# A change to a kernel

A Trainium2 kernel in raw Bass. Each change is traced through the code before it is run; then its result is given, and at the end why.

## The inputs

The reference program's inputs, by name, type and shape:

~~~text
L0_attn_x: float32 [8, 512, 128]
L0_attn_Wq: float32 [128, 128]
L0_attn_bq: float32 [128]
L0_attn_Wk: float32 [128, 128]
L0_attn_bk: float32 [128]
L0_attn_Wv: float32 [128, 128]
L0_attn_bv: float32 [128]
L0_attn_Wp: float32 [128, 128]
L0_attn_bp: float32 [128]
L0_attn_lambda_q1: float32 [8, 1, 8]
L0_attn_lambda_k1: float32 [8, 1, 8]
L0_attn_lambda_q2: float32 [8, 1, 8]
L0_attn_lambda_k2: float32 [8, 1, 8]
L0_ffn_router_weight: float32 [8, 128]
L0_ffn_ff_pre_act_weight: float32 [8, 512, 128]
L0_ffn_gate_weight: float32 [8, 512, 128]
L0_ffn_ff_post_act_weight: float32 [8, 128, 512]
L1_attn_W_K: float32 [16, 64, 128]
L1_attn_W_Q: float32 [16, 64, 128]
L1_attn_W_V: float32 [16, 64, 128]
L1_attn_W_O: float32 [128, 1024]
L1_ffn_router_w: float32 [128, 8]
L1_ffn_router_bias: float32 []
L1_ffn_gate_w: float32 [8, 128, 64]
L1_ffn_up_w: float32 [8, 128, 64]
L1_ffn_down_w: float32 [8, 64, 128]
L1_ffn_s_gate_w: float32 [128, 256]
L1_ffn_s_up_w: float32 [128, 256]
L1_ffn_s_down_w: float32 [256, 128]
~~~

## The kernel

This version passes the check below. Parts that the changes do not touch are left out, as marked.

~~~python
from collections import Counter
import numpy as np
import concourse.bass as bass
from concourse import mybir
from concourse.alu_op_type import AluOpType as ALU
F32 = mybir.dt.float32
F32R = mybir.dt.float32r
BF16 = mybir.dt.bfloat16
I32 = mybir.dt.int32
U32 = mybir.dt.uint32
ACT = mybir.ActivationFunctionType
AX = mybir.AxisListType
NB = 8
NT = 32
# ... lines 15 to 36 stand in the diff
NEG = -1e10
NG = 4 * NB
AR1_AT = 16512
NPT = 8
NWS = 4
NEO = 4
NGR = 4
# ... lines 44 to 53 left out
    def wait_ge(self, sem, value):
        if value > self.seen.get(sem.name, 0):
            self.e.wait_ge(sem, value)
            self.seen[sem.name] = value
class Signal:
    def __init__(self, nc, name, marks, step=1):
        self.sem = nc.alloc_semaphore(name)
# ... lines 61 to 65 left out
    def inc(self, *mark):
        assert self.marks[self.n] == mark, (self.sem.name, self.marks[self.n], mark)
        self.n += 1
        return self.sem, self.step
    def at(self, *mark):
        return self.sem, self.value[mark]
class Chain:
    def __init__(self, nc, name):
        self.sem = nc.alloc_semaphore(name)
        self.n = 0
    def inc(self):
        self.n += 1
        return self.sem, 1
    def last(self):
        return self.sem, self.n
class Load:
    def __init__(self, nc, name):
        self.sem = nc.alloc_semaphore(name)
        self.n = 0
    def inc(self):
        self.n += 1
        return self.sem, 16
    def at(self, n):
        return self.sem, 16 * n
def schedule():
# ... lines 91 to 101 left out
    def add(kind, *key):
        units.append((kind, key))
        for k in EMPTIED.get(kind, ()):
            units.append((k, key))
# ... lines 106 to 126 left out
    def list_rows(b):
# ... lines 128 to 133 left out
        yield
        fill("number", b)
# ... lines 136 to 142 stand in the diff
            add(kind, h)
            yield
# ... lines 145 to 157 left out
    def behind(b, at):
# ... lines 159 to 177 left out
        if b > 0:
# ... lines 179 to 181 left out
                add("scale", "r", p, at - 8)
            if at == 13:
# ... lines 184 to 191 stand in the diff
                        add(kind, n // 2)
            if at == 14:
# ... lines 194 to 200 left out
        if at in (9, 13):
# ... lines 202 to 265 left out
    def last_batch():
# ... lines 267 to 274 left out
        yield from route(NB - 1)
        now["chosen"] = True
        while now["half"] == 0:
            yield
# ... lines 279 to 291 stand in the diff
        for a in range(4):
            add("wqk", a)
# ... lines 294 to 331 left out
    def returned(b):
        if b != 1:
            yield from fetched(b)
        for _ in range(6 if b > 1 else 0):
            yield
        for t in range(4):
            add("combine", b, t)
            yield
            if b > 1 and t == 1:
                yield
                yield
    def prep1(b):
        add("ln", "c", b)
        yield
        add("apply", "c", b)
        yield
# ... lines 348 to 354 stand in the diff
            yield
        yield from fetched(1)
    side = [last_batch(), last_lists()]
    def beside_pass():
        for part in side:
# ... lines 360 to 366 stand in the diff
            side = [begin()]
        now["rows"] = PASSES[p][1]
        add("hidden", p, 0)
        add("hidden", p, 1)
        now["half"] = 0
        beside_pass()
        if p + 1 < NP_:
            add("xturn", p + 1)
# ... lines 375 to 382 stand in the diff
            add("rows", p + 3)
            add("weights", p + 3)
    add("outward", NP_ - 1)
# ... lines 386 to 505 left out
def program(nc, T, out):
# ... lines 507 to 511 left out
    PE, DVE, ACTE, POOL, SP = (Engine(e) for e in (nc.tensor, nc.vector, nc.scalar, nc.gpsimd, nc.sync))
    V, S, G, M, Q = nc.vector, nc.scalar, nc.gpsimd, nc.tensor, nc.sync
    def sb(name, shape, dt=F32):
        return nc.alloc_sbuf_tensor(name, shape, dt)
    def dram(name, shape, dt=F32):
        return nc.dram_tensor(name, shape, dt, kind="Internal").ap()
    def whole(t):
        return t[tuple(slice(None) for _ in t.shape)]
    ar1 = sb("ar1", [128, 16384])
# ... lines 521 to 530 left out
    identr = nc.alloc_sbuf_tensor("identr", [128, 128], F32R)
    identf = identr[:, :].bitcast(F32)
    onesf = sb("onesf", [128, 128])
# ... lines 534 to 536 left out
    w0 = sb("w0", [128, 4, 128])
# ... lines 538 to 547 left out
    bank = [nc.alloc_psum_tensor(f"bank{i}", [128, 512], F32) for i in range(4)]
# ... lines 549 to 570 stand in the diff
    idx = [sb(f"idx{n}", [128, NT], U32) for n in range(2)]
    widx = [sb(f"widx{h}", [128, COLS[h]], U32) for h in range(2)]
    ridx = [sb(f"ridx{h}", [128, COLS[h]], U32) for h in range(2)]
    segm = sb("segm", [128, 256])
    xsT = sb("xsT", [128, 512])
    zrow = sb("zrow", [128, 512])
    wv1, wo1 = sb("wv1", [128, 1024]), sb("wo1", [128, 8, 128])
    gw1, uw1, dw1 = sb("gw1", [128, 768]), sb("uw1", [128, 768]), sb("dw1", [128, 6, 128])
# ... lines 579 to 586 stand in the diff
    def zero_rows(i, a):
# ... lines 588 to 614 left out
    gat = [[ar2[:, 6656 + 256 * i + 128 * n:6784 + 256 * i + 128 * n] for n in range(2)] for i in range(NGR)]
    wqk = [res[:, :], oT[:, :]] + [att[i][:, :, :].rearrange("p t d -> p (t d)") for i in range(2)]
# ... lines 617 to 632 left out
    def B4(b):
        return slice(4 * b, 4 * b + 4)
# ... lines 635 to 642 left out
    c_pe, c_dve, c_act, c_pool = (Chain(nc, n) for n in ("own_pe", "own_dve", "own_act", "own_pool"))
    BY_ACT = ("turn", "shift", "at", "rturn", "place", "turn1", "rturn1", "gturn")
    BY_DVE = ("q", "k", "v", "lam", "fin", "op", "logits", "table", "hit", "more", "tied", "heads", "op1", "down")
# ... lines 646 to 662 left out
    s_mdve = Signal(nc, "misc_by_dve", [m for m in misc_uses if m[0] in BY_DVE or (m[0] == "v1" and m[3] == 0)])
# ... lines 664 to 674 left out
    s_seg = Signal(nc, "segments", [("seg",)])
# ... lines 676 to 705 left out
    s_tab = Signal(nc, "table", of("rows_of"))
# ... lines 707 to 735 left out
    s_aw = Signal(nc, "gate_weighed", [k for k in of("gate") if k[1] < 4])
    s_down = Signal(nc, "down", [k for k in of("down") if k[0] % 2 == 0])
    s_y = Signal(nc, "down_added", s_down.marks)
    a_x = [Load(nc, f"a_x{b}") for b in range(NB)]
    a_w0, a_rt, a_cst, a_w1, a_wqk, a_zr = (Load(nc, f"a_{n}") for n in ("w0", "rt", "cst", "w1", "wqk", "zr"))
    a_zq, a_st0 = Load(nc, "a_zq"), Load(nc, "a_st_first")
    a_dq, a_dk, a_dm, a_st, a_st_late, a_ones, a_ms = (
        [Load(nc, f"a_{n}{i}") for i in range(2)] for n in ("dq", "dk", "dm", "st", "st_late", "ones", "ms"))
    a_eo = [Load(nc, f"a_eo{i}") for i in range(NEO)]
    a_zero = [Load(nc, f"a_zero{b}") for b in range(NB)]
    a_sc = [Load(nc, f"a_sc{i}") for i in range(3)]
    a_wx, a_xe, a_ga = ([Load(nc, f"a_{n}{i}") for i in range(NWS)] for n in ("wx", "xe", "ga"))
    a_out = [Load(nc, f"a_out{b}") for b in range(NB)]
    a_gd = [Load(nc, f"a_gd{b}") for b in range(NB)]
    a_gw = [Load(nc, f"a_gw{i}") for i in range(2)]
    def sc_ring(b):
# ... lines 752 to 765 stand in the diff
        b = Gr // 4
# ... lines 767 to 787 left out
    def stored(n):
        return [a_eo[i].at((n - i + NEO - 1) // NEO) for i in range(NEO)]
# ... lines 790 to 797 left out
    def sync_program():
        def load(sem, dst, src):
            Q.dma_start(dst, src).then_inc(*sem.inc())
        def begin():
# ... lines 802 to 840 left out
        def k_rows(b):
# ... lines 842 to 848 left out
            for a in (0, 2):
                Q.dma_start(dk[i][:, 8 * a:8 * a + 8, :], qkp[1][:, 0, :]).then_inc(*a_dk[i].inc())
            SP.wait_ge(*low_done("k", b))
            Q.dma_start(dk[i][:, 8:16, :], qkp[1][:, 1, :]).then_inc(*a_dk[i].inc())
        def shift(Gr):
            i = Gr % 2
            SP.wait_ge(*s_mact.at("shift", Gr))
            if Gr >= 2:
                SP.wait_ge(*a_ms[i].at(2 * (Gr // 2)))
            Q.dma_start(dm[i], mT[i]).then_inc(*a_dm[i].inc())
# ... lines 859 to 874 stand in the diff
            Q.dma_start(gd[b].rearrange("e (t n) -> t e n", t=4), gT[b % 2][:, :]).then_inc(*a_gd[b].inc())
        def gates_in(b):
            i = b % 2
            SP.wait_ge(*a_gd[b].at(1))
            if b < 2:
                SP.wait_ge(*s_v.at(8 * (NB - 1) - 1, 3))
            else:
                SP.wait_ge(*s_aw.at(b - 2, 3))
# ... lines 883 to 901 left out
    def tensor_program():
        def turned(src, use):
            PE.wait_ge(*misc_free(*use))
            PE.wait_ge(*s_id.at("identf"))
            for t, s in enumerate(src[:, 128 * t:128 * t + 128] for t in range(4)):
                ins = M.transpose(misc[:, 128 * t:128 * t + 128].bitcast(F32R), s, identr[:, :])
# ... lines 908 to 972 left out
        def at(b):
            PE.wait_ge(*s_diff.at(b))
            turned(att_r[b % 2], ("at", b))
        def op(b):
            PE.wait_ge(*s_mact.at("at", b))
            PE.wait_ge(*misc_free("op", b))
            for t in range(4):
                ins = M.matmul(misc[:, 128 * t:128 * t + 128], aT[:, 128 * t:128 * t + 128], w0[:, 3, :],
# ... lines 981 to 985 left out
        def logits(stage, b):
            if stage == "r":
                PE.wait_ge(*s_mact.at("rturn", b))
                PE.wait_ge(*a_rt.at(1))
                xT, w = xsT[:, :], rt0
            else:
                PE.wait_ge(*s_mact.at("rturn1", b))
                PE.wait_ge(*a_w1.at(7))
                xT, w = xT4[:, 512 * b:512 * b + 512], rt1
            PE.wait_ge(*misc_free("logits", stage, b))
            for t in range(4):
# ... lines 997 to 1004 stand in the diff
            PE.wait_ge(*misc_free("place", b))
            M.matmul(misc[:, 128:160], ustrict[:, :], flat(rsel, b), start=True, stop=False)
            M.matmul(misc[:, 128:160], onesf[:, :], ahead.rearrange("p t e -> p (t e)"), start=False,
                     stop=True).then_inc(*s_full.inc("place", b))
# ... lines 1009 to 1015 stand in the diff
            PE.wait_ge(*rows_in_of(p))
# ... lines 1017 to 1020 left out
            for t in range(w // 128):
                ins = M.transpose(row_bank[:, 128 * t:128 * t + 128].bitcast(F32R), xe_r[p % NWS][:, t, :],
# ... lines 1023 to 1037 left out
        def outward(p):
            i, w = p % 2, PASSES[p][1]
            W = wx[p % NWS][:, 2, :].rearrange("p (f d) -> p f d", f=4)
# ... lines 1041 to 1045 left out
            for t in range(w // 128):
                for f in range(4):
                    ins = M.matmul(po[i][:, 128 * t:128 * t + 128], hT[i][f][:, 128 * t:128 * t + 128], W[:, f, :],
# ... lines 1049 to 1196 left out
    def scalar_program():
# ... lines 1198 to 1223 left out
        def scale(stage, b, half):
# ... lines 1225 to 1233 left out
            for t in (2 * half, 2 * half + 1):
                ins = S.activation(dst[:, t, :], x[:, 4 * b + t, :], ACT.Identity, bias=nm[:, t:t + 1],
                                   scale=rstd[:, t:t + 1])
            if half:
                ins.then_inc(*s_norm_a.inc(stage, b))
        def lam_():
            ACTE.wait_ge(*c_dve_lam)
            S.activation(lamw[:, 20:22], lamw[:, 18:20], ACT.Exp).then_inc(*s_lam.inc("act"))
        def zero(i):
            ACTE.wait_ge(*s_id.at("zrow"))
            S.copy(ar1r[32:64, 8192 * i:8192 * i + 8192].rearrange("p (m n) -> p m n", n=512),
# ... lines 1245 to 1252 stand in the diff
            if Gr >= 2:
                ACTE.wait_ge(*a_dm[i].at(Gr // 2))
            S.copy(mT[i], misc[0:32, 0:128]).then_inc(*s_mact.inc("shift", Gr))
        def exp_(Gr, kb, j):
            n = s_st.no[Gr, kb, j]
            ACTE.wait_ge(*s_st.at(Gr, kb, j))
            S.activation(pt[n % NPT], bST[n % 3], ACT.Exp, scale=QK_SCALE).then_inc(*s_ex.inc(Gr, kb, j))
# ... lines 1260 to 1264 left out
        def at(b):
            ACTE.wait_ge(*s_full.at("at", b))
            if b:
                ACTE.wait_ge(*s_full.at("op", b - 1))
            S.copy(aT[:, :], misc[:, :]).then_inc(*s_mact.inc("at", b))
# ... lines 1270 to 1370 left out
    def vector_program():
        def after():
            DVE.wait_ge(*c_dve.last())
# ... lines 1374 to 1398 left out
        def apply(stage, b):
# ... lines 1400 to 1414 left out
            for t in range(4):
                ins = V.tensor_scalar(dst[:, t, :], x[:, 4 * b + t, :], mv[:, t, 0:1], rstd[:, t:t + 1],
# ... lines 1417 to 1423 left out
        def low_part(what, b, src):
            n = "qk".index(what)
            DVE.wait_ge(*s_hi.at(what, b))
            ins = V.scalar_tensor_tensor(qkp[n][:, 1, :].bitcast(F32R), src[:, :], bqk[:, n:n + 1], qkp[n][:, 0, :],
# ... lines 1428 to 1440 left out
        def lam_():
# ... lines 1442 to 1450 left out
            V.tensor_tensor(lamw[:, 22:23], lamw[:, 20:21], lamw[:, 21:22], ALU.subtract).then_inc(*c_dve.inc())
# ... lines 1452 to 1455 left out
            V.tensor_copy(nlv[:, :], misc[:, 0:1]).then_inc(*s_mdve.inc("lam"))
        def consts():
# ... lines 1458 to 1465 stand in the diff
            DVE.wait_ge(*s_sc.at(Gr, c))
            if Gr >= 2:
                DVE.wait_ge(*s_mp.at(Gr - 2))
            V.tensor_reduce(mx[Gr % 2][:, col:col + 1], bS[n % 3], AX.X, ALU.max,
# ... lines 1470 to 1515 left out
        def chosen(stage, b):
            B, pr, K = B4(b), (rp if stage == "r" else rd), (2 if stage == "r" else 4)
# ... lines 1518 to 1526 left out
        def place(b):
            B = B4(b)
            DVE.wait_ge(*s_sel.at("r", b))
            V.tensor_tensor_scan(flat(rpx, b), c_seg8, flat(rsel, b), 0.0, ALU.mult, ALU.add).then_inc(*c_dve.inc())
            after()
            V.scalar_tensor_tensor(rf0[:, B, :], rpx[:, B, :], 1.0, rsel[:, B, :], ALU.is_equal, ALU.mult)
            V.scalar_tensor_tensor(rf1[:, B, :], rpx[:, B, :], 2.0, rsel[:, B, :], ALU.is_equal,
                                   ALU.mult).then_inc(*s_f.inc(b))
        def rows_at(b):
# ... lines 1536 to 1619 stand in the diff
            nch, n1 = COLS[h], PAIRS[h]
# ... lines 1621 to 1647 stand in the diff
            V.tensor_tensor(hT[p % 2][f][:, 0:w], pg[f][:, 0:w], sg[f][:, 0:w], ALU.mult).then_inc(*s_hm.inc(p, f))
        tau, cnt, hit = (rs8[:, 8 * n:8 * n + 8] for n in range(3))
        cand, cnt3, hit3 = (rq[:, 3 * n:3 * n + 3, :] for n in range(3))
        flat3, four = [a.rearrange("p k e -> p (k e)") for a in (cand, cnt3, hit3)], [128, 3, E, NT]
        def weigh():
            DVE.wait_ge(*s_sel.at("r", NB - 1))
            V.tensor_tensor(rd, rp, rsel, ALU.mult).then_inc(*c_dve.inc())
            after()
            V.tensor_reduce(r32[0][:, :], rd, AX.X, ALU.add).then_inc(*c_dve.inc())
            after()
            V.tensor_scalar(r32[1][:, :], r32[0][:, :], EPS, None, ALU.max).then_inc(*c_dve.inc())
            after()
            V.reciprocal(r32[2][:, :], r32[1][:, :]).then_inc(*c_dve.inc())
            after()
            V.tensor_tensor(rw, rd, r32[2][:, :, None].broadcast_to([128, NT, E]), ALU.mult).then_inc(*c_dve.inc())
            after()
            V.scalar_tensor_tensor(ewm, by_expert(rw), -1.0, by_expert(rsel), ALU.add, ALU.add)
            V.memset(tau, 0.0).then_inc(*c_dve.inc())
        def try_(bit):
            after()
            for n in range(3):
                ins = V.tensor_scalar(cand[:, n, :].bitcast(I32), tau.bitcast(I32), (n + 1) << bit, None,
                                      ALU.bitwise_or)
            ins.then_inc(*c_dve.inc())
# ... lines 1672 to 1702 left out
        def keep():
# ... lines 1704 to 1711 left out
            V.tensor_tensor(rpos, rpos, rg, ALU.mult).then_inc(*c_dve.inc())
        def back(n):
            f = (rf0, rf1)[n]
            after()
            V.tensor_tensor(rd, f, rpos, ALU.mult)
            V.tensor_tensor(rq, f, rw, ALU.mult).then_inc(*c_dve.inc())
            after()
# ... lines 1719 to 1727 stand in the diff
            DVE.wait_ge(*s_idx.at("idx"))
            V.tensor_tensor(r32[0][:, :], kw_[0][:, :], kw_[1][:, :], ALU.add).then_inc(*c_dve.inc())
            after()
            V.tensor_scalar(r32[1][:, :], r32[0][:, :], EPS, None, ALU.max).then_inc(*c_dve.inc())
            after()
            V.reciprocal(r32[2][:, :], r32[1][:, :]).then_inc(*c_dve.inc())
# ... lines 1734 to 1736 left out
        def combine(b, t):
# ... lines 1738 to 1824 left out
    def pool_program():
        def after():
            POOL.wait_ge(*c_pool.last())
# ... lines 1828 to 1885 left out
        def stack(b, m):
# ... lines 1887 to 1890 left out
            else:
                sem, pairs = (a_st[0], slice(2, 8)) if part else (a_st0, slice(0, 2))
# ... lines 1893 to 1897 left out
            if m < 4:
                POOL.wait_ge(*a_dq[i].at(2 * (b // 2 + 1)))
                POOL.wait_ge(*a_zq.at(2))
                dst, src, rows, of_ = qst[i], dq[i], 18 if n else 16, 0
            else:
                POOL.wait_ge(*a_dk[i].at(3 * (b // 2 + 1)))
                dst, src, rows, of_ = kst[i], dk[i], 16, 8 * n
# ... lines 1905 to 1926 left out
        def chosen(stage, b):
            B, K = B4(b), (2 if stage == "r" else 4)
            POOL.wait_ge(*s_eq.at(stage, b))
            G.tensor_tensor(rpx[:, B, :], rpx[:, B, :], over(r32[3], b), ALU.add).then_inc(*c_pool.inc())
            after()
            G.tensor_scalar(rpx[:, B, :], rpx[:, B, :], K + 0.5, None, ALU.is_lt).then_inc(*c_pool.inc())
            after()
            G.tensor_tensor(rq[:, B, :], rpx[:, B, :], rq[:, B, :], ALU.mult).then_inc(*c_pool.inc())
# ... lines 1935 to 1942 stand in the diff
                if t:
                    after()
# ... lines 1945 to 1956 stand in the diff
            G.tensor_tensor(rq[:, B, :], rf1[:, B, :], rd[:, B, :], ALU.mult).then_inc(*s_pick.inc(b, 1))
        def rows_at(b):
            for n in range(2):
                POOL.wait_ge(*s_red.at(b, n))
# ... lines 1961 to 1973 stand in the diff
            POOL.wait_ge(*s_tab.at(h))
            for b in ((EARLY, NB)[h] - 2, (EARLY, NB)[h] - 1):
# ... lines 1976 to 1978 left out
            else:
# ... lines 1980 to 1986 stand in the diff
            POOL.wait_ge(*s_tab.at(h))
# ... lines 1988 to 1994 left out
            G.indirect_dma_start(
# ... lines 1996 to 2012 stand in the diff
            w, c = 128 * (UNITS[u][2] + 1), 2 * (u % 4)
            POOL.wait_ge(*s_r1.at(u))
            for a in range(2):
                p = pr_[(2 * u + a) % NP][:, 0:w]
                G.tensor_scalar(p, p, rd1[:, c + a:c + a + 1], 1.0, ALU.mult, ALU.mult).then_inc(*s_p1.inc(u, a))
# ... lines 2018 to 2037 left out
def layout(inputs):
# ... lines 2039 to 2058 left out
    r["ones"] = np.ones((2, 4096), np.float32)
    r["zeros"] = np.zeros((16, 1024), np.float32)
    r["rt1"] = c(f["L1_ffn_router_w"])
    r["rb1"] = c(np.broadcast_to(f["L1_ffn_router_bias"], (128, 1)))
    p = np.arange(128, dtype=np.float32)[:, None]
# ... lines 2064 to 2073 stand in the diff
    from concourse.bass_utils import run_bass_kernel_spmd
    arrays = layout(inputs)
# ... lines 2076 to 2082 left out
~~~

## The check

Each version is built for the chip and then run in the instruction-level simulator with its race detector on. The run must end, and the outputs must be finite and agree with the reference within bounds. A version can fail by a data race, a semaphore race, a deadlock, NaN or inf, wrong values, a read of memory that it has not written, or a refusal by the build. The simulator fills memory that was never written with NaN and refuses most reads of bytes that still belong to an earlier tile. The race detector takes semaphore waits and drains, with what follows from them, as order. Queue order serves between TensorE's matmuls and transposes, except in the row-tile case below; on another engine it does not order a compute instruction's write after an earlier compute instruction's read, whatever the distance. It also counts as data races, when nothing orders them, two engines on one PSUM bank and 32-partition quadrant, reads included; two matmuls from different row tiles of one tiling mode into one bank and quadrant; and two Pool instructions in which different Q7 cores both read or both write the same 16 partitions, the cores being counted from each operand's start partition. A wait on an engine's compute instruction covers its earlier compute instructions. Most reads of SBUF or PSUM bytes last written under another tensor's name are refused, padding included.

## Change 1, to the kernel above

~~~diff
--- before.py
+++ after.py
@@ -15,22 +15,23 @@
 E = 8
 CAP = 1280
 EARLY = 6
-LIST = (512 * EARLY, 512 * (NB - EARLY))
-PAIRS, SINGLES = (24, 8), 7
-COLS = [n + SINGLES for n in PAIRS]
-ROWS = [256 * n + 128 * SINGLES for n in PAIRS]
+FIRST = 17
+LIST = 512 * NB
+PAIRS, SINGLES = (FIRST, 15), (0, 7)
+COLS = [n + m for n, m in zip(PAIRS, SINGLES)]
+ROWS = 256 * sum(PAIRS) + 128 * sum(SINGLES)
 def pass_order():
     passes = []
-    for h, widths in ((0, [256] * PAIRS[0] + [128] * SINGLES), (1, [256] + [128, 256] * SINGLES)):
+    for h, widths in ((0, [256] * FIRST), (1, [256, 128] * SINGLES[1] + [256] * (PAIRS[1] - SINGLES[1]))):
         n = Counter()
         for w in widths:
             passes.append((h, w, n[w]))
             n[w] += 1
-        assert (n[256], n[128]) == (PAIRS[h], SINGLES)
+        assert (n[256], n[128]) == (PAIRS[h], SINGLES[h])
     return passes
 PASSES = pass_order()
-FIRST = sum(h == 0 for h, w, n in PASSES)
 NP_ = len(PASSES)
+SOON = FIRST + E + SINGLES[1]
 LATE = 14
 EPS = 1.1920929e-07
 LN_EPS = 1e-5
@@ -136,7 +137,7 @@
         yield
         for t in range(4):
             add("scatter", b, t)
-            for _ in range(4):
+            for _ in range(2):
                 yield
     def table(h):
         for kind in ("table", "spans", "lines", "rows_of"):
@@ -184,8 +185,8 @@
                 add("likely", "r", p)
                 add("top", "r", p)
             if b == NB - 1:
-                if at in (7, 9, 10, 13):
-                    add({7: "spans", 9: "lines", 10: "rows_of", 13: "locate"}[at], 0)
+                if at in (7, 9, 10):
+                    add({7: "spans", 9: "lines", 10: "rows_of"}[at], 0)
                 for n, (kind, when) in enumerate(((k, w) for k, w in zip(("weights", "rows") * 4,
                                                                          (11, 11, 12, 12, 13, 14, 15, 15)))):
                     if at == when:
@@ -279,13 +280,12 @@
         yield from table(1)
         yield from capacity()
     def last_lists():
-        for _ in range(5):
-            yield
+        yield
         yield from list_rows(NB - 2)
         while not now["chosen"] or now["half"] == 0:
             yield
         yield from list_rows(NB - 1)
-        add("locate", 1)
+        add("locate")
         yield
         yield from qk_weights()
     def qk_weights():
@@ -348,7 +348,15 @@
         add("turn1", b)
         yield
     def begin():
-        yield from returned(0)
+        for t in range(4):
+            for n in range(2):
+                add("fetch", 0, t, n)
+            yield
+        yield
+        for t in range(4):
+            add("combine", 0, t)
+            if t % 2:
+                yield
         yield from prep1(0)
         for a in range(2):
             add("heads", 0, 0, a)
@@ -360,7 +368,7 @@
             next(part, None)
     add("xturn", 0)
     for p in range(NP_):
-        if p == FIRST + 2:
+        if p == SOON + 1:
             for part in side:
                 for x in part:
                     pass
@@ -375,8 +383,7 @@
         add("hidden", p, 2)
         add("hidden", p, 3)
         now["half"] = 1
-        if p < FIRST + 2 or PASSES[p][1] == 256:
-            beside_pass()
+        beside_pass()
         if p:
             add("outward", p - 1)
         if NWS <= p + 3 < NP_:
@@ -549,22 +556,22 @@
     pS = [nc.alloc_psum_tensor(f"pS{i}", [128, 1024], F32) for i in range(2)]
     misc = bank[3]
     rt0 = sb("rt0", [128, E])
-    cst = sb("cst", [128, 191])
-    c_pass, c_row, c_p, c_seg8 = cst[:, 0:31], cst[:, 31:86], cst[:, 86:87], cst[:, 87:119]
-    c_steps, c_wrow = cst[:, 119:143], cst[:, 143:159]
-    c_list, c_single = ((cst[:, n:n + 8], cst[:, n + 8:n + 16]) for n in (159, 175))
+    cst = sb("cst", [128, 165])
+    c_pass, c_row, c_p, c_seg8 = cst[:, 0:22], cst[:, 22:59], cst[:, 59:60], cst[:, 60:92]
+    c_steps, c_wrow, c_list, c_single = cst[:, 92:125], cst[:, 125:149], cst[:, 149:157], cst[:, 157:165]
     rr = sb("rr", [128, 11, NT, E])
     rd, rp, rsrt, rg, rq, rpx, rsel, rw, rpos, rf0, rf1 = (rr[:, n] for n in range(11))
     re_ = sb("re", [128, 5, E, NT])
     ewm, eg, eq, epos, etmp = (re_[:, n] for n in range(5))
-    rsum = sb("rsum", [128, NT + 2, E])
+    rsum = sb("rsum", [128, NT + 1, E])
     escan_ = sb("escan", [128, 256])
     escan = escan_[:, :]
     rs8 = sb("rs8", [128, 24])
-    table8 = [sb(f"table{h}", [128, 8, 2, 8]) for h in range(2)]
-    tab = sb("tab", [128, 2, COLS[0]])
-    more_at = sb("more_at", [128, 16])
-    work = [re_[:, :, :, :].rearrange("p a e t -> p (a e t)"), sb("work1", [128, 2 * 16 * COLS[1] + 64])[:, :]]
+    table8 = sb("table8", [128, 34, 8])
+    room = sb("room", [128, 1])
+    tab = sb("tab", [128, 2, max(COLS)])
+    more_at = sb("more_at", [128, 24])
+    work = [re_[:, :, :, :].rearrange("p a e t -> p (a e t)"), sb("work1", [128, 2 * 24 * COLS[1]])[:, :]]
     r32 = [sb(f"r32_{n}", [128, NT]) for n in range(4)]
     kw_ = [sb(f"kw{n}", [128, NT]) for n in range(2)]
     sidx = [sb(f"sidx{n}", [128, NT], U32) for n in range(2)]
@@ -579,8 +586,8 @@
     rt1, rb1 = sb("rt1", [128, E]), sb("rb1", [128, 1])
     nm1, den1, rd1 = (sb(n, [128, 8]) for n in ("nm1", "den1", "rd1"))
     xT4 = sb("xT4", [128, 4096])
-    rows_in = [dram(f"rows_in{h}", [E * LIST[h], 128]) for h in range(2)]
-    rows_out = [dram(f"rows_out{h}", [ROWS[h] + 1, 128]) for h in range(2)]
+    rows_in = dram("rows_in", [E * LIST, 128])
+    rows_out = dram("rows_out", [ROWS + 1, 128])
     ab = ar1r[:, :].rearrange("p (r s i n) -> p r s i n", r=2, s=2, i=8)
     qst = [ab[:, i, 0] for i in range(2)]
     kst = [ab[:, i, 1] for i in range(2)]
@@ -752,14 +759,12 @@
         return 2 if b == NB - 1 else b % 2
     def scattered(b):
         return a_sc[sc_ring(b)].at(8 if b == NB - 1 else 8 * (b // 2 + 1))
-    def list_of(b):
-        return int(b >= EARLY)
     def weights_col(p):
         h, w, n = PASSES[p]
         return n if w == 256 else PAIRS[h] + n
     def rows_col(p):
         h, w, n = PASSES[p]
-        return 2 * n if w == 256 else 2 * PAIRS[h] + n
+        return 2 * FIRST * h + (2 * n if w == 256 else 2 * PAIRS[h] + n)
     def rows_in_of(p):
         return a_xe[p % NWS].at(p // NWS + 1)
     def stacked(Gr):
@@ -859,16 +864,14 @@
         def clear(b, half):
             SP.wait_ge(*s_id.at("zrow"))
             behind_land(min(4 * b + 3 + half, NG - 1))
-            h = list_of(b)
-            at = 512 * (b - EARLY * h)
-            rows = rows_in[h].rearrange("(e n) d -> e n d", e=E)[4 * half:4 * half + 4, at:at + 512, :]
+            rows = rows_in.rearrange("(e n) d -> e n d", e=E)[4 * half:4 * half + 4, 512 * b:512 * b + 512, :]
             Q.dma_start(rows.rearrange("e (p r) d -> p e (r d)", p=128),
                         zrow[:, None, :].broadcast_to([128, 4, 512])).then_inc(*a_zero[b].inc())
         def outward(p):
             i, (h, w, n) = p % NEO, PASSES[p]
             at = 128 * rows_col(p)
             SP.wait_ge(*s_eo.at(p))
-            Q.dma_start(rows_out[h][at:at + w, :].rearrange("(p t) d -> p (t d)", p=128),
+            Q.dma_start(rows_out[at:at + w, :].rearrange("(p t) d -> p (t d)", p=128),
                         eo[i][:, 0:w]).then_inc(*a_eo[i].inc())
         def gates_out(b):
             SP.wait_ge(*s_mact.at("gturn", b))
@@ -997,8 +1000,7 @@
                 ins = M.matmul(misc[:, 8 * t:8 * t + 8], xT[:, 128 * t:128 * t + 128], w[:, :], start=True, stop=True)
             ins.then_inc(*s_full.inc("logits", stage, b))
         def place(b):
-            h = list_of(b)
-            ahead = rsum[:, 4 * b + h:4 * b + h + 4, :]
+            ahead = rsum[:, 4 * b:4 * b + 4, :]
             PE.wait_ge(*s_sum.at(b))
             PE.wait_ge(*s_sel.at("r", b))
             PE.wait_ge(*s_id.at("ustrict"))
@@ -1009,7 +1011,7 @@
         def table(h):
             PE.wait_ge(*s_sum.at((EARLY, NB)[h] - 1))
             PE.wait_ge(*misc_free("table", h))
-            M.matmul(misc[:, 0:8], onesf[:, :], rsum[:, (4 * EARLY, NT + 1)[h], :], start=True,
+            M.matmul(misc[:, 0:8], onesf[:, :], rsum[:, (4 * EARLY, NT)[h], :], start=True,
                      stop=True).then_inc(*s_full.inc("table", h))
         def xturn(p):
             w = PASSES[p][1]
@@ -1245,8 +1247,7 @@
                    zrow[32:64, None, :].broadcast_to([32, 16, 512])).then_inc(*s_za.inc(i))
         def consts():
             ACTE.wait_ge(*s_id.at("zrow"))
-            for h in range(2):
-                S.dma_start(rows_out[h][ROWS[h]:ROWS[h] + 1, :], zrow[0:1, 0:128]).then_inc(*a_zr.inc())
+            S.dma_start(rows_out[ROWS:ROWS + 1, :], zrow[0:1, 0:128]).then_inc(*a_zr.inc())
         def shift(Gr):
             i = Gr % 2
             ACTE.wait_ge(*s_full.at("shift", Gr))
@@ -1458,8 +1459,7 @@
             V.memset(segm[:, :], 1.0).then_inc(*c_dve.inc())
             after()
             V.memset(segm[:, 0:256:NT], 0.0)
-            V.memset(rsum[:, 0, :], 0.0)
-            V.memset(rsum[:, 4 * EARLY + 1, :], 0.0).then_inc(*s_seg.inc("seg"))
+            V.memset(rsum[:, 0, :], 0.0).then_inc(*s_seg.inc("seg"))
         def scores(Gr, c):
             n = s_sc.no[Gr, c]
             col = 4 * (2 * (c // 8) + c % 2) + c % 8 // 2
@@ -1536,84 +1536,139 @@
             for n, src in enumerate((rg, rq)):
                 DVE.wait_ge(*s_pick.at(b, n))
                 V.tensor_reduce(r32[n][:, B4(b)], src[:, B4(b), :], AX.X, ALU.add).then_inc(*s_red.inc(b, n))
-        def of_list(h):
-            return (table8[h][:, n] for n in range(3))
-        def counts_of(h):
-            return table8[h][:, 3, 0], table8[h][:, 4, 0], table8[h][:, 4, 1], table8[h][:, 3, 1], table8[h][:, 5, 0]
-        def results_of(h):
-            return table8[h][:, 6, 0], table8[h][:, 6, 1], table8[h][:, 7, 0]
+        n_first, whole, cov, beyond, to_beyond, at_beyond, made, to_made = (table8[:, n] for n in range(8))
+        n_all, pieces, pairs, left, p_rest, p_first, others, to_first, to_others = (table8[:, n] for n in range(8, 17))
+        made_rest, to_singles = table8[:, 17], table8[:, 18]
+        base = [table8[:, 19:20], table8[:, 20:23]]
+        limit, less = table8[:, 23:26], table8[:, 26:29]
+        to_place, more_place = table8[:, 29:33], table8[:, 26:29]
+        odd = table8[:, 33, 0:1]
+        place_ = [table8[:, 23:24], sb("place1", [128, 3, 8])[:, :, :]]
+        KINDS = (1, 3)
+        ones8 = segm[:, 1:9]
         def table(h):
-            n_all, pieces, pairs, made, left = counts_of(h)
-            odd = table8[h][:, 7, 1]
             DVE.wait_ge(*s_full.at("table", h))
             DVE.wait_ge(*s_seg.at("seg"))
             DVE.wait_ge(*a_cst.at(1))
-            V.tensor_copy(n_all, misc[:, 0:8]).then_inc(*s_mdve.inc("table", h))
+            n_ = (n_first, n_all)[h]
+            V.tensor_copy(n_, misc[:, 0:8]).then_inc(*s_mdve.inc("table", h))
             DVE.wait_ge(*s_mdve.at("table", h))
-            many = LIST[h] // 128
+            many = (2 * EARLY, 4 * NB)[h]
             steps = work[h][:, 0:8 * many].rearrange("p (e s) -> p e s", s=many)
-            V.tensor_tensor(steps, n_all[:, :, None].broadcast_to([128, E, many]),
-                            c_steps[:, None, 0:many].broadcast_to([128, E, many]), ALU.is_gt).then_inc(*c_dve.inc())
-            after()
+            at = c_steps[:, 0:many] if h else c_steps[:, 2:2 * many + 1:2]
+            V.tensor_tensor(steps, n_[:, :, None].broadcast_to([128, E, many]), at[:, None, :].broadcast_to([128, E, many]),
+                            (ALU.is_ge, ALU.is_gt)[h]).then_inc(*c_dve.inc())
+            after()
+            if h == 0:
+                V.tensor_reduce(whole, steps, AX.X, ALU.add).then_inc(*c_dve.inc())
+                after()
+                V.tensor_scalar(cov, whole, 2.0, None, ALU.min).then_inc(*c_dve.inc())
+                after()
+                V.tensor_tensor(beyond, whole, cov, ALU.subtract)
+                V.tensor_reduce(room[:, :], cov, AX.X, ALU.add).then_inc(*c_dve.inc())
+                return
             V.tensor_reduce(pieces, steps, AX.X, ALU.add)
             V.tensor_reduce(pairs, steps[:, :, 1:many:2], AX.X, ALU.add).then_inc(*c_dve.inc())
             after()
             V.scalar_tensor_tensor(left, pairs, -2.0, pieces, ALU.mult, ALU.add).then_inc(*c_dve.inc())
             after()
-            V.tensor_reduce(odd[:, 0:1], left, AX.X, ALU.add).then_inc(*c_dve.inc())
-            after()
-            last_two = table8[h][:, 4, :, 7:8]
-            V.scalar_tensor_tensor(last_two, odd[:, None, 0:1].broadcast_to([128, 2, 1]), E - 0.5, last_two, ALU.is_ge,
+            V.tensor_reduce(odd, left, AX.X, ALU.add).then_inc(*c_dve.inc())
+            after()
+            last_two = table8[:, 9:11, 7:8]
+            V.scalar_tensor_tensor(last_two, odd[:, None, :].broadcast_to([128, 2, 1]), E - 0.5, last_two, ALU.is_ge,
                                    ALU.add).then_inc(*c_dve.inc())
         def spans(h):
-            n_all, pieces, pairs, made, left = counts_of(h)
-            end, base, place_ = of_list(h)
-            begin, limit, further = results_of(h)
-            after()
-            V.tensor_tensor_scan(end[:, 0], segm[:, 1:9], pairs, 0.0, ALU.mult, ALU.add).then_inc(*c_dve.inc())
-            after()
-            V.tensor_tensor(base[:, 0], end[:, 0], pairs, ALU.subtract).then_inc(*c_dve.inc())
-            after()
-            both = table8[h][:, 0:2, 0]
-            V.tensor_scalar(both, both, float(PAIRS[h]), None, ALU.min).then_inc(*c_dve.inc())
-            after()
-            V.tensor_tensor(made, end[:, 0], base[:, 0], ALU.subtract).then_inc(*c_dve.inc())
-            after()
-            V.scalar_tensor_tensor(left, made, -2.0, pieces, ALU.mult, ALU.add).then_inc(*c_dve.inc())
-            after()
-            V.tensor_tensor_scan(end[:, 1], segm[:, 1:9], left, float(PAIRS[h]), ALU.mult,
-                                 ALU.add).then_inc(*c_dve.inc())
-            after()
-            V.tensor_tensor(base[:, 1], end[:, 1], left, ALU.subtract)
-            V.scalar_tensor_tensor(place_[:, 0], base[:, 0], -256.0, c_list[h], ALU.mult, ALU.add)
-            V.scalar_tensor_tensor(place_[:, 1], made, 256.0, c_single[h], ALU.mult, ALU.add)
-            V.tensor_scalar(begin, base[:, 0], 256.0, -float(ROWS[h]), ALU.mult, ALU.add)
-            V.tensor_scalar(limit, made, 256.0, None, ALU.mult).then_inc(*c_dve.inc())
-            after()
-            V.scalar_tensor_tensor(place_[:, 1], base[:, 1], -128.0, place_[:, 1], ALU.mult, ALU.add)
-            V.scalar_tensor_tensor(further, end[:, 0], -2.0, base[:, 1], ALU.mult, ALU.add).then_inc(*c_dve.inc())
-            after()
-            V.tensor_scalar(further, further, float(PAIRS[h]), 128.0, ALU.add, ALU.mult)
-            at = place_.rearrange("p k e -> p (k e)")
+            if h == 0:
+                first_spans()
+            else:
+                rest_spans()
+            after()
+            at = place_[h].rearrange("p k e -> p (k e)")
+            n = 8 * KINDS[h]
             V.tensor_copy(more_at[:, 0:1], at[:, 0:1])
-            V.tensor_tensor(more_at[:, 1:16], at[:, 1:16], at[:, 0:15], ALU.subtract).then_inc(*c_dve.inc())
+            V.tensor_tensor(more_at[:, 1:n], at[:, 1:n], at[:, 0:n - 1], ALU.subtract).then_inc(*c_dve.inc())
+        def first_spans():
+            after()
+            V.tensor_scalar(room[:, :], room[:, :], -1.0, float(FIRST), ALU.mult, ALU.add)
+            V.tensor_tensor_scan(to_beyond, ones8, beyond, 0.0, ALU.mult, ALU.add).then_inc(*c_dve.inc())
+            after()
+            V.tensor_tensor(at_beyond, to_beyond, beyond, ALU.subtract).then_inc(*c_dve.inc())
+            after()
+            both = table8[:, 4:6]
+            V.tensor_scalar(both, both, room[:, 0:1], None, ALU.min).then_inc(*c_dve.inc())
+            after()
+            V.tensor_tensor(made, to_beyond, at_beyond, ALU.subtract).then_inc(*c_dve.inc())
+            after()
+            V.tensor_tensor(made, made, cov, ALU.add).then_inc(*c_dve.inc())
+            after()
+            V.tensor_tensor_scan(to_made, ones8, made, 0.0, ALU.mult, ALU.add).then_inc(*c_dve.inc())
+            after()
+            V.tensor_tensor(base[0][:, 0], to_made, made, ALU.subtract).then_inc(*c_dve.inc())
+            after()
+            V.scalar_tensor_tensor(place_[0][:, 0], base[0][:, 0], -256.0, c_list, ALU.mult, ALU.add).then_inc(*c_dve.inc())
+        def rest_spans():
+            at_first, at_others, at_singles = (base[1][:, n] for n in range(3))
+            after()
+            V.tensor_tensor(p_rest, pairs, made, ALU.subtract)
+            V.scalar_tensor_tensor(pieces, made, -2.0, pieces, ALU.mult, ALU.add).then_inc(*c_dve.inc())
+            after()
+            V.tensor_scalar(p_first, p_rest, 1.0, None, ALU.min).then_inc(*c_dve.inc())
+            after()
+            V.tensor_tensor(others, p_rest, p_first, ALU.subtract)
+            V.tensor_tensor_scan(to_first, ones8, p_first, 0.0, ALU.mult, ALU.add).then_inc(*c_dve.inc())
+            after()
+            V.tensor_tensor(at_first, to_first, p_first, ALU.subtract)
+            V.tensor_tensor_scan(to_others, ones8, others, 0.0, ALU.mult, ALU.add).then_inc(*c_dve.inc())
+            after()
+            V.tensor_tensor(at_others, to_others, others, ALU.subtract).then_inc(*c_dve.inc())
+            after()
+            for n in (to_others, at_others):
+                ins = V.tensor_scalar(n, n, to_first[:, 7:8], float(PAIRS[1]), ALU.add, ALU.min)
+            ins.then_inc(*c_dve.inc())
+            after()
+            V.tensor_tensor(made_rest, to_others, at_others, ALU.subtract).then_inc(*c_dve.inc())
+            after()
+            V.tensor_tensor(made_rest, made_rest, p_first, ALU.add).then_inc(*c_dve.inc())
+            after()
+            V.scalar_tensor_tensor(left, made_rest, -2.0, pieces, ALU.mult, ALU.add).then_inc(*c_dve.inc())
+            after()
+            V.tensor_tensor_scan(to_singles, ones8, left, float(PAIRS[1]), ALU.mult, ALU.add).then_inc(*c_dve.inc())
+            after()
+            V.tensor_tensor(at_singles, to_singles, left, ALU.subtract)
+            V.tensor_copy(limit[:, 0], made)
+            V.tensor_tensor(limit[:, 1], made, p_first, ALU.add)
+            V.tensor_tensor(limit[:, 2], made, made_rest, ALU.add).then_inc(*c_dve.inc())
+            after()
+            V.tensor_scalar(limit, limit, 256.0, None, ALU.mult).then_inc(*c_dve.inc())
+            after()
+            V.scalar_tensor_tensor(less[:, 0:2], base[1][:, 0:2], -256.0, limit[:, 0:2], ALU.mult, ALU.add)
+            V.scalar_tensor_tensor(less[:, 2], at_singles, -128.0, limit[:, 2], ALU.mult, ALU.add).then_inc(*c_dve.inc())
+            after()
+            V.tensor_tensor(place_[1][:, 0:2], less[:, 0:2], c_list[:, None, :].broadcast_to([128, 2, 8]), ALU.add)
+            V.tensor_tensor(place_[1][:, 2], less[:, 2], c_single, ALU.add)
+            V.tensor_scalar(to_place[:, 0], base[0][:, 0], 256.0, -float(ROWS), ALU.mult, ALU.add)
+            V.tensor_scalar(to_place[:, 1:3], less[:, 0:2], -1.0, 256.0 * FIRST - ROWS, ALU.mult, ALU.add)
+            V.tensor_scalar(to_place[:, 3], less[:, 2], -1.0, 256.0 * FIRST + 128.0 * PAIRS[1] - ROWS, ALU.mult,
+                            ALU.add).then_inc(*c_dve.inc())
+            after()
+            V.tensor_tensor(more_place, to_place[:, 1:4], to_place[:, 0:3], ALU.subtract).then_inc(*c_dve.inc())
         def grids(h):
-            n = 16 * COLS[h]
-            return [work[h][:, n * a:n * a + n].rearrange("p (c e) -> p c e", e=16) for a in range(2)]
+            n = 8 * KINDS[h] * COLS[h]
+            return [work[h][:, n * a:n * a + n].rearrange("p (c e) -> p c e", e=8 * KINDS[h]) for a in range(2)]
         def summed(h, n, what):
             nch = COLS[h]
-            wide = [128, nch, 16]
-            after()
-            V.tensor_tensor(grids(h)[0], grids(h)[1], what[:, None, :].broadcast_to(wide),
+            wide = [128, nch, 8 * KINDS[h]]
+            after()
+            V.tensor_tensor(grids(h)[0], grids(h)[1], what[:, None, 0:8 * KINDS[h]].broadcast_to(wide),
                             ALU.mult).then_inc(*c_dve.inc())
             after()
             V.tensor_reduce(tab[:, n, 0:nch], grids(h)[0], AX.X, ALU.add).then_inc(*c_dve.inc())
         def lines(h):
             nch = COLS[h]
-            base = table8[h][:, 1].rearrange("p k e -> p (k e)")
-            wide = [128, nch, 16]
-            V.tensor_tensor(grids(h)[1], c_pass[:, 0:nch, None].broadcast_to(wide), base[:, None, :].broadcast_to(wide),
-                            ALU.is_ge).then_inc(*c_dve.inc())
+            begins = base[h].rearrange("p k e -> p (k e)")
+            wide = [128, nch, 8 * KINDS[h]]
+            V.tensor_tensor(grids(h)[1], c_pass[:, 0:nch, None].broadcast_to(wide),
+                            begins[:, None, :].broadcast_to(wide), ALU.is_ge).then_inc(*c_dve.inc())
             summed(h, 0, c_wrow)
             summed(h, 1, more_at)
         def rows_of(h):
@@ -1621,27 +1676,27 @@
             after()
             V.tensor_scalar(widx[h][:, :], tab[:, 0, 0:nch], c_p, None, ALU.add)
             at, loc = tab[:, 1, 0:nch], escan[:, 0:nch]
-            V.scalar_tensor_tensor(loc[:, 0:n1], at[:, 0:n1], 0.5, c_row[:, 0:n1], ALU.mult, ALU.add)
-            V.tensor_tensor(loc[:, n1:nch], at[:, n1:nch], c_row[:, 2 * n1:2 * n1 + SINGLES],
-                            ALU.add).then_inc(*c_dve.inc())
-            after()
-            V.tensor_scalar(ridx[h][:, 0:n1], loc[:, 0:n1], E * LIST[h] / 2 - 1.0, None, ALU.min)
-            V.tensor_scalar(ridx[h][:, n1:nch], loc[:, n1:nch], E * LIST[h] - 1.0, None,
-                            ALU.min).then_inc(*s_tab.inc(h))
-        def locate(h):
-            begin, limit, further = results_of(h)
-            tiles = slice(4 * EARLY * h, 4 * EARLY if h == 0 else NT)
-            n = tiles.stop - tiles.start
-            past = work[h][:, 0:n * E].rearrange("p (t e) -> p t e", e=E)
-            def all_tiles(a):
-                return a[:, None, :].broadcast_to([128, n, E])
-            DVE.wait_ge(*s_tab.at(h))
-            V.tensor_tensor(past, rpos[:, tiles, :], all_tiles(limit), ALU.is_ge).then_inc(*c_dve.inc())
-            after()
-            V.tensor_tensor(past, past, all_tiles(further), ALU.mult)
-            V.tensor_tensor(rpos[:, tiles, :], rpos[:, tiles, :], all_tiles(begin), ALU.add).then_inc(*c_dve.inc())
-            after()
-            V.tensor_tensor(rpos[:, tiles, :], rpos[:, tiles, :], past, ALU.add).then_inc(*c_dve.inc())
+            ins = V.scalar_tensor_tensor(loc[:, 0:n1], at[:, 0:n1], 0.5, c_row[:, 0:n1], ALU.mult, ALU.add)
+            if SINGLES[h]:
+                ins = V.tensor_tensor(loc[:, n1:nch], at[:, n1:nch], c_row[:, 2 * n1:2 * n1 + SINGLES[h]], ALU.add)
+            ins.then_inc(*c_dve.inc())
+            after()
+            ins = V.tensor_scalar(ridx[h][:, 0:n1], loc[:, 0:n1], E * LIST / 2 - 1.0, None, ALU.min)
+            if SINGLES[h]:
+                ins = V.tensor_scalar(ridx[h][:, n1:nch], loc[:, n1:nch], E * LIST - 1.0, None, ALU.min)
+            ins.then_inc(*s_tab.inc(h))
+        def locate():
+            wide = [128, 3, NT, E]
+            past = work[1][:, 0:3 * NT * E].rearrange("p (k t e) -> p k t e", k=3, e=E)
+            DVE.wait_ge(*s_tab.at(1))
+            V.tensor_tensor(past, rpos[:, None, :, :].broadcast_to(wide), limit[:, :, None, :].broadcast_to(wide),
+                            ALU.is_ge).then_inc(*c_dve.inc())
+            after()
+            V.tensor_tensor(past, past, more_place[:, :, None, :].broadcast_to(wide), ALU.mult)
+            V.tensor_tensor(rpos, rpos, to_place[:, 0:1, :].broadcast_to([128, NT, E]), ALU.add).then_inc(*c_dve.inc())
+            for k in range(3):
+                after()
+                V.tensor_tensor(rpos, rpos, past[:, k], ALU.add).then_inc(*c_dve.inc())
         def hidden(p, f):
             w = PASSES[p][1]
             DVE.wait_ge(*s_silu.at(p, f))
@@ -1719,9 +1774,7 @@
             V.tensor_reduce(r32[0][:, :], rd, AX.X, ALU.add)
             V.tensor_reduce(kw_[n][:, :], rq, AX.X, ALU.add).then_inc(*c_dve.inc())
             after()
-            m = 4 * EARLY
-            V.tensor_scalar(idx[n][:, 0:m], r32[0][:, 0:m], float(ROWS[0]), None, ALU.add)
-            ins = V.tensor_scalar(idx[n][:, m:NT], r32[0][:, m:NT], float(ROWS[1]), None, ALU.add)
+            ins = V.tensor_scalar(idx[n][:, :], r32[0][:, :], float(ROWS), None, ALU.add)
             if n:
                 ins.then_inc(*s_idx.inc("idx"))
         def share():
@@ -1935,8 +1988,7 @@
             after()
             G.tensor_tensor(rsel[:, B, :], rg[:, B, :], rq[:, B, :], ALU.add).then_inc(*s_sel.inc(stage, b))
         def ahead(b):
-            h = list_of(b)
-            sums = rsum[:, 4 * b + h:4 * b + h + 5, :]
+            sums = rsum[:, 4 * b:4 * b + 5, :]
             POOL.wait_ge(*s_sel.at("r", b))
             POOL.wait_ge(*s_seg.at("seg"))
             for t in range(4):
@@ -1945,12 +1997,12 @@
                 ins = G.tensor_tensor(sums[:, t + 1, :], sums[:, t, :], rsel[:, 4 * b + t, :], ALU.add)
                 ins.then_inc(*(c_pool.inc() if t < 3 else s_sum.inc(b)))
         def place(b):
-            B, h = B4(b), list_of(b)
+            B = B4(b)
             if b:
                 POOL.wait_ge(*s_sum.at(b))
             POOL.wait_ge(*s_mact.at("place", b))
             POOL.wait_ge(*s_f.at(b))
-            G.tensor_tensor(rd[:, B, :], rpos[:, B, :], c_list[h][:, None, :].broadcast_to([128, 4, E]),
+            G.tensor_tensor(rd[:, B, :], rpos[:, B, :], c_list[:, None, :].broadcast_to([128, 4, E]),
                             ALU.add).then_inc(*c_pool.inc())
             after()
             G.tensor_tensor(rg[:, B, :], rf0[:, B, :], rd[:, B, :], ALU.mult).then_inc(*s_pick.inc(b, 0))
@@ -1961,13 +2013,12 @@
                 ins = G.tensor_scalar(sidx[n][:, B4(b)], r32[n][:, B4(b)], 0.0, None, ALU.add)
             ins.then_inc(*s_sidx.inc(b))
         def scatter(b, t):
-            h = list_of(b)
             POOL.wait_ge(*s_sidx.at(b))
             POOL.wait_ge(*normed("r", b))
             POOL.wait_ge(*a_zero[b].at(2))
             for n in range(2):
                 G.indirect_dma_start(
-                    rows_in[h], bass.IndirectOffsetOnAxis(ap=sidx[n][:, 4 * b + t:4 * b + t + 1], axis=0),
+                    rows_in, bass.IndirectOffsetOnAxis(ap=sidx[n][:, 4 * b + t:4 * b + t + 1], axis=0),
                     xs[b % 2][:, t, :], None).then_inc(*a_sc[sc_ring(b)].inc())
         def rows(p):
             i, (h, w, n) = p % NWS, PASSES[p]
@@ -1980,7 +2031,7 @@
                 POOL.wait_ge(*st_done(NB - 2))
             at = weights_col(p)
             G.indirect_dma_start(
-                ar1[:, 256 * i:256 * i + w], None, rows_in[h].rearrange("(r t) d -> r (t d)", t=w // 128),
+                ar1[:, 256 * i:256 * i + w], None, rows_in.rearrange("(r t) d -> r (t d)", t=w // 128),
                 bass.IndirectOffsetOnAxis(ap=ridx[h][:, at:at + 1], axis=0)).then_inc(*a_xe[i].inc())
         def weights(p):
             i, h, n = p % NWS, PASSES[p][0], weights_col(p)
@@ -1996,17 +2047,16 @@
                 wx_at[i], None, wx_rows,
                 bass.IndirectOffsetOnAxis(ap=widx[h][:, n:n + 1], axis=0)).then_inc(*a_wx[i].inc())
         def fetch(b, t, n):
-            h = list_of(b)
             if b:
                 POOL.wait_ge(*s_comb.at(b - 1, t))
             else:
                 POOL.wait_ge(*pv_done(NB - 1))
-            POOL.wait_ge(*a_zr.at(2))
+            POOL.wait_ge(*a_zr.at(1))
             POOL.wait_ge(*s_idx.at("idx"))
-            for done in stored(NP_ if h else FIRST):
+            for done in stored(NP_ if b else SOON):
                 POOL.wait_ge(*done)
             G.indirect_dma_start(
-                gat[t][n], None, rows_out[h],
+                gat[t][n], None, rows_out,
                 bass.IndirectOffsetOnAxis(ap=idx[n][:, 4 * b + t:4 * b + t + 1],
                                           axis=0)).then_inc(*a_ga[t].inc())
         def norm(u):
@@ -2064,10 +2114,9 @@
     def row(v):
         return np.broadcast_to(np.asarray(v, np.float32)[None], (128, len(v)))
     r["cst"] = c(np.concatenate(
-        [row(np.arange(31)), 128 * row(np.arange(55)) + p, p, row(np.tile([0] + [1] * 7, 4)), row(128 * np.arange(24)),
-         row([0] + [128] * 7 + [-896] + [128] * 7)]
-        + [row(LIST[h] * np.arange(E)) for h in range(2)]
-        + [row(LIST[h] * np.arange(E) - 128 * PAIRS[h]) for h in range(2)], axis=1))
+        [row(np.arange(22)), 128 * row(np.arange(37)) + p, p, row(np.tile([0] + [1] * 7, 4)), row(128 * np.arange(33)),
+         row([0] + [128] * 7 + ([-896] + [128] * 7) * 2),
+         row(LIST * np.arange(E)), row(LIST * np.arange(E) - 128 * PAIRS[1])], axis=1))
     return r
 def kernel(**inputs):
     from concourse import bacc
~~~

### Trace

1. Hunks in order.
   - Constants: one `LIST` of 4096 rows per expert, `FIRST = 17`, `PAIRS = (17, 15)`, `SINGLES = (0, 7)`, `COLS = [17, 22]`, `SOON = 32`.
   - Schedule: fewer yields in `list_rows` and `last_lists`, one `locate`, a new `begin`, side work drained at `p == SOON + 1`, `beside_pass` unconditional.
   - SBUF: `cst` 165 wide, `rsum` with NT+1 rows, a single `table8`, `room`, `tab`, `more_at`, `work1`, later `place1`.
   - DRAM: one `rows_in`, one `rows_out`; `rows_col`, `clear`, `outward`, `scatter`, `rows` and `fetch` re-indexed.
   - PE: `place` and `table` read the shorter `rsum`. ACT: one zero-row DMA, so one `a_zr` increment.
   - DVE: `table`, `spans`, `lines`, `rows_of`, `locate`, `back` rewritten. Pool: `ahead`, `place`. Host: `cst`.

2. Sizes. `cst` is 22+37+1+32+33+24+8+8 = 165, matching the slices 0:22, 22:59, 59:60, 60:92, 92:125, 125:149, 149:157, 157:165. Pass widths: part 0 has 17 of 256; part 1 has 7+8 = 15 of 256 and 7 of 128; the assertion holds and NP_ = 39. `ROWS` sums to 256*32+128*7 = 9088, plus a zero row. `work1` holds 2*24*22 = 1056 columns, exactly two grids; part 0 needs 272 of the 1280 in `re_`. Growth is about 2 KiB per partition.

3. Prefix counts. `ahead(b)` writes `rsum` rows 4b+1 to 4b+4 from 4b; b = 0 starts at the memset row 0, b = 6 at row 24, b = 7 ends at 32. `table(0)` reads row 24 and `table(1)` row 32, in a tensor of 33 rows. The removed second memset leaves no reader of a fresh start.

4. Do the 17 early passes read only finished rows? For h = 0 the steps compare `n >= 256, 512, ..., 3072`, so `whole` is floor(n/256). The first six batches give 6144 choices, and the sum of floors is at least (6144-8*255)/256 > 16, hence 17 or more. `cov` takes at most 16; `room` is at least 1 and clamps the scan of `beyond`. All 17 passes are therefore complete pairs below each expert's early count. Scatters of batches 6 and 7 land above that count, and `clear(6)` starts at row 3072, so none touches a gathered row.

5. Could one tensor make gather against scatter a race anyway? Version one already issues `scatter` n=0 and n=1 into one tensor without a wait between them, and waits only `a_zero[b]` while later clears may be in flight. The printed race-free accesses thus depend on actual rows, and by rows these are disjoint. A gather beside such writes is new, so some doubt stays.

6. Remaining spans. At h = 1 the piece count is ceil(n/128), summing to at most 71; eight odd experts get one added to rows 9 and 10 (`pieces`, `pairs`) of expert 7. `p_rest` cannot be negative, since `made` is at most floor(n/256). First pairs start at 0 to 7, others follow at `to_first[7]` clamped to 15. Spilled pieces become singles: 35 pairs and one odd give 3 pairs spilled, 6+1 = 7 singles. Begins ascend over first, others, singles, as the telescoped `more_at` and `c_wrow` (0, -896, -896) require.

7. Addresses. A single at local column 15+s uses `c_row` column 30+s, 1920 rows too far, and `c_single` subtracts 128*15. On output, `rows_col` gives 34+30+n in 128-row units; `to_place[:, 3]` with 256*17+128*15 and `128*at_singles` (first value 15) gives the same. Pair output 256*(17+at_first)+pos-limit agrees too. The `-ROWS` is undone in `back`, and zero selects the zero row.

8. Aliases in `table8`. `place_[0]` shares row 23 with `limit`, but is read in `spans(0)`, whose increment is followed by many `after()` waits before `limit` is written. `more_place` shares 26:29 with `less`; the writer comes after an `after()` covering the `place_` and `to_place` instructions that read `less`. `room` is updated beside the scan, then awaited before `both` uses it. `lines` begins without `after()`, yet it overwrites only `work`, whose step readers were covered by later waits, and `base` was covered before `more_at`. `tab` reads in `rows_of(0)` are covered by its own `after()`.

9. `locate`. `past` is 768 columns of `work1`. It waits `s_tab.at(1)`, and the last Pool read of `rpos` lies before `rows_at`, which waits `s_pick`; `add("locate")` follows `list_rows(NB - 1)`. Table(1) is added by `last_batch`, advanced first in each step; after the same `half` test it needs about four steps, while `list_rows` needs eight for scatters alone, so the queue does not place `locate` before `rows_of(1)`.

10. Can `rows(17)` sit on Pool ahead of `scatter(7, 3)`? `rows(17)` is added at the end of p = 14, after 30 side steps. With k yields before the scatters in `list_rows`, `scatter(7, 3)` comes at step about 2k+16, or 2k+17 if the `half` test costs a step. It fits while k is at most 6 or 7. The lines setting k and the length of `route` are left out; the cut from four yields to two and from five to one moves in the needed direction. Unproven, not contradicted.

11. Early fetch. Batch 0 waits the first 32 stores: 17 early passes, then 7 alternating couples and one pair, that is pairs 0 to 7 and all singles. An expert with `whole >= 2` keeps 512 rows in `cov`; with 1, rows 256 to 511 fall in its first later pair or a single; with 0, batch 0 has fewer than 256 rows. `outward(31)` is added at p = 32 and `begin` starts at p = 33, so Pool waits on an issued store. `stored(32)` is 8 per ring. The last `rows(38)` is added at p = 35, six steps into `begin`; `fetched(1)` comes after five fetch yields, two combine yields and more, so its wait for all stores blocks no gather. The zero row waits one `a_zr` increment, matching one DMA.

12. Weighing. Values and hazards on printed lines close. The riskiest new access is the gather from a shared `rows_in` beside later scatters, closed by the floor comparison `is_ge` and the clamp with `room`. The remaining risk is a Pool-order deadlock at `rows(17)`. The forecast is a pass.

Verdict before the run: it passes the check (chance of passing: 75 in 100).

### Result

The version failed with a data race.

~~~text
RaceCondition: Single-core race (core 0)
WRITE(r32_0) without proper synchronization with prior op READ(r32_0) which is Pool instruction #524, but this WRITE is only synchronized with Pool instructions through #521.
Prior Instruction I-20443 :  PL TensorScalarPtr wait:S[row_sums]>=15 out=[dt.uint32@sidx0_set+28:[[32, 128], [1, 4]]] in=[dt.float32@r32_0_set+28:[[32, 128], [1, 4]], 0] op0=AluOpType.add reverse0=False op1=AluOpType.bypass reverse1=False apply_transpose=False is_tensor_scalar_addr=False is_scalar_tensor_tensor=False is_tensor_tensor_scan=False negate_second_output=False 
Current Instruction I-15517 : DVE TensorReduce wait:S[own_dve]>=229 out=[dt.float32@r32_0_set:[[32, 128], [1, 32]]] in=[dt.float32@rr_set:[[2816, 128], [8, 32], [1, 8]]] op=AluOpType.add axis=AxisListType.X  update:S[own_dve]++1
~~~

## Trying a fix

Pool #524 is `rows_at(7)`, n = 0: it reads columns 28 to 31 of `r32[0]` after `row_sums` reaches 15. The DVE writer I-15517 reduces all of `rd` into `r32[0]`; `weigh` and `back` both hold that line, and `weigh`, first after the list, is likely. `own_dve` 229 orders it only behind DVE, and its Pool coverage ends at #521, likely `s_pick` (7, 1). The shortened yields in `list_rows` and `last_lists` likely moved `list_rows(NB - 1)` ahead of the reuse. `r32[1]` has the same hazard at n = 1. DVE must wait for `s_sidx` of batch 7, which follows both Pool reads. At the end of DVE's `rows_at(7)` both required `s_red` increments are already issued, and every later writer is covered; in `weigh` that order is unproven.

~~~diff
--- before.py
+++ after.py
@@ -1537,4 +1537,6 @@
                 DVE.wait_ge(*s_pick.at(b, n))
                 V.tensor_reduce(r32[n][:, B4(b)], src[:, B4(b), :], AX.X, ALU.add).then_inc(*s_red.inc(b, n))
+            if b == NB - 1:
+                DVE.wait_ge(*s_sidx.at(b))
         n_first, whole, cov, beyond, to_beyond, at_beyond, made, to_made = (table8[:, n] for n in range(8))
         n_all, pieces, pairs, left, p_rest, p_first, others, to_first, to_others = (table8[:, n] for n in range(8, 17))
~~~

The last `s_sidx` increment orders both Pool reads before all later DVE writes of `r32[0]` and `r32[1]`, and no later increment of that semaphore can race. Memory is unchanged. Pool's `rows_at(7)` needs only DVE reductions already issued; a deadlock would need an earlier Pool unit waiting for a later DVE unit, which is unlikely. A second fault hidden behind the first, in `locate` or the early fetch, is the larger risk. Chance of passing: 77 in 100.

The patched version passed the check.

The run confirms that a wait on `s_sidx` of batch 7 closes the race (not run on a chip). It cures the fault. The cause is wrong that "`weigh` and `back` both hold that line": the reduction in `back` has no increment. What #521 is, and the effect of the yields, were guesses. A wait in `weigh` before its reduction would also serve.

## Why change 1 failed

Of the printed lines only those of `weigh` fit the writer: its reduction of `rd` increments `own_dve`, while the one in `back` ends without an increment. A write to shared scratch needs a wait that follows the other engine's read. The Pool signal that `weigh` waits on, `s_sel`, comes before `place` and `rows_at` on Pool, and `s_pick` still comes before the `sidx` read.

The same lines stand in the passing kernel. There the slower pacing likely put `weigh` on DVE before batch 7's reduction, or after a wait that covers Pool's read; the race detector goes by waits, so coming later in time alone would not have been enough.

On a chip the engines are independent, and the Trainium skill's architecture page calls unsynced access to the same memory a real hazard: weight sums could replace scatter indices (not run).

The trace in hindsight. No step visited `weigh`, whose text the diff does not alter but whose place in time it likely does. Step 9 asked only about `rpos` and `rows_of(1)` when it compared the paces of `last_batch` and `last_lists`; step 10 treated the shorter `for _ in range(2):` and the single `yield` in `last_lists` as a matter of Pool order alone.

The printed code of `weigh` has whole-width writes of `r32[0]` and `r32[1]` and no wait that covers Pool's reads of them. Step 12's "hazards on printed lines close" was therefore false, and so was its claim that only a Pool-order deadlock remained as a risk.

Step 10's possible deadlock at `rows(17)` did not appear. The patch leaves the yields and the order of units as they were, and the patched version ended its run.

To carry over. When a change moves work in a generated schedule, check each shared scratch tensor such as `r32` for a write on one engine that overlaps bytes another engine reads earlier, and require a wait that covers the read rather than a signal issued before it.
